# A change to a kernel

A Trainium2 kernel in raw Bass for eight cores. Each change is traced through the code before it is run; then its result is given, and at the end why.

## The kernel

This version passes the check below. Parts that the changes do not touch are left out, as marked.

~~~python
from contextlib import ExitStack
from concourse import mybir
F32 = mybir.dt.float32
F32R = mybir.dt.float32r
ALU = mybir.AluOpType
ACT = mybir.ActivationFunctionType
P = 128
CORES = 8
ALL_GRAPHS = 16
B = ALL_GRAPHS // CORES
N, D, H = 512, 384, 12
HD = D // H
GH = P // HD
G = H // GH
C = N // P
HALF = N // 2
BLOCKS = 2 * G
WAVES = G * C
# ... lines 19 to 21 left out
WORK = 4
# ... lines 23 to 25 left out
DMA = 16
# ... lines 27 to 29 left out
PARTS = {"x": 1, "q": 1, "k": 2, "v": 2, "n": 1, "w": 1, "r": 1}
FREED_AFTER = {"t": 1, "x": 2, "q": 2, "k": 3, "v": 3, "n": 2, "r": 2, "w": 2}
FIRST_STEPS = [("q", 0), ("k", 0), 0, 1, 2, 3]
# ... lines 33 to 63 stand in the diff
    def __init__(self, layer, graph):
        self.layer, self.graph = layer, graph
    def before(self):
        return Unit(self.layer, self.graph - 1) if self.graph or not self.layer else Unit(0, B - 1)
LAST = Unit(1, B - 1)
class Signal:
    def __init__(self, sem, layer0=1, layer1=None):
        self.sem = sem
        self.per = (layer0, layer0 if layer1 is None else layer1)
    def at(self, unit, count):
        return unit.graph * self.per[unit.layer] + unit.layer * B * self.per[0] + count
    def begun(self, unit, count):
        return self.at(unit, count) > 0
def is_last(unit):
    return unit.layer == LAST.layer and unit.graph == LAST.graph
def place(t):
    wave = t // GH
# ... lines 81 to 87 stand in the diff
    return t - swaps_until(unit, t)
def two_layer_graph_attention(nc, x, x_turned, adj, wq0, wk0, wv0, bv0, wo0, bo0,
                              wq1, bq1, wk1, bk1, wv1, bv1, beta, out):
    with ExitStack() as ctx:
        def sb(name, shape, dt=F32):
            return ctx.enter_context(nc.sbuf_tensor(name, [P] + shape, dt))
        def signal(name, layer0=1, layer1=None):
            return Signal(ctx.enter_context(nc.semaphore(name)), layer0, layer1)
# ... lines 96 to 109 left out
        bias = sb("bias", [C, N])
        x_rows = sb("x_rows", [B, C, D])
        scratch = sb("scratch", [C, D])
        v_new = scratch
        out_rows = scratch
        spread = scratch[:].rearrange("p c d -> p (c d)").rearrange("p (g q) -> p g q", g=G)
        xT_hi = sb("xT_hi", [G, N], F32R)
        xT_lo = sb("xT_lo", [G, N], F32R)
# ... lines 118 to 132 stand in the diff
        var_eps = sb("var_eps", [C])
        rstd = sb("rstd", [C])
        ps_s = ctx.enter_context(nc.psum_tensor("ps_s", [P, GH, N], F32))
        ps_work = ctx.enter_context(nc.psum_tensor("ps_work", [P, WORK, N], F32))
# ... lines 137 to 142 left out
        w_pool_hi, w_pool_out = signal("w_pool_hi"), signal("w_pool_out")
# ... lines 144 to 147 left out
        xin_loaded = [signal(f"xin_loaded{i}") for i in range(B)]
        raw_loaded = signal("raw_loaded", 2 * DMA)
        scored = signal("scored", SLOTS_OF_UNIT)
        maxed = signal("maxed", SLOTS_OF_UNIT)
        expd = signal("expd", SLOTS_OF_UNIT)
# ... lines 153 to 159 stand in the diff
        spread_out = signal("spread_out", G, 0)
        bias_masked = signal("bias_masked", 0, C)
        bias_out = signal("bias_out", C)
        v_placed = signal("v_placed", G)
        att_hi_out, att_lo_out = signal("att_hi_out", G, 0), signal("att_lo_out", G, 0)
# ... lines 165 to 174 left out
        job_ready = {kind: signal(f"{kind}_ready", *counts) for kind, counts in per_job.items()}
        job_hi = {kind: signal(f"{kind}_hi_out", *per_job[kind]) for kind in "x"}
        job_out = {kind: signal(f"{kind}_out", *per_job[kind]) for kind in "qkvnr"}
        job_out |= {"w": summed, "x": signal("x_out", G, G)}
        def nodes(t, unit):
            return t[unit.graph].rearrange("(c p) d -> p c d", p=P)
        def features(t):
# ... lines 182 to 188 stand in the diff
        q_raw = wide(x_rows[:, 1].rearrange("p c d -> p (c d)")[:, 0:G * D])
        k_raw = wide(oT[:].rearrange("p g n -> p (g n)")[:, 0:G * D])
        one, rest, every = slice(0, P), slice(P, D), slice(0, D)
        q_scale = (float(D) ** -0.5, float(HD) ** -0.5)
# ... lines 193 to 196 left out
        def parts_of(i):
            _, m, columns, landed, factor = pieces[i]
# ... lines 199 to 205 left out
        def jobs_in(slot, own, post, nxt):
            whose_unit = {"own": own, "post": post, "next": nxt}
            return [(kind, whose_unit[whose], i, slot - start)
                    for kind, whose, i, start in SCHEDULES[own.layer, own.graph] if start <= slot < start + PARTS[kind]]
        def jobs_done(slot, own, post, nxt):
            return [(kind, unit, i) for kind, unit, i, part in jobs_in(slot, own, post, nxt)
                    if part == PARTS[kind] - 1]
# ... lines 213 to 223 stand in the diff
            taken, until, holder = {}, [0] * WORK, [None] * WORK
            def take(kind, unit, i, freed):
                seat = min(range(WORK), key=lambda n: until[n])
                taken[key(kind, unit, i)] = seat, holder[seat]
                until[seat], holder[seat] = freed, (kind, unit, i)
            for n, step in enumerate(first_steps()):
                if not isinstance(step, int):
                    take(*step, n - 100)
            slots_before = [0]
            def unit(own, post, nxt):
                for slot in range(SLOTS_OF_UNIT):
# ... lines 235 to 249 stand in the diff
        def coming(slot, own, nxt):
            unit, t = (own, slot + GH) if slot + GH < SLOTS_OF_UNIT else (nxt, slot + GH - SLOTS_OF_UNIT)
            return None if unit is None else (unit, t)
        seat_of = seats()
        def seat(kind, unit, i):
            return ps_work[:, seat_of[key(kind, unit, i)][0]]
        def seat_left(kind, unit, i):
            before = seat_of[key(kind, unit, i)][1]
            if before is None:
                return None
# ... lines 260 to 267 stand in the diff
            def load_weight(i):
                source, _, columns, landed, _ = pieces[i]
                sp.dma_start(landed[:, :, columns], features(source)[:, :, columns]).then_inc(w_loaded[i].sem, DMA)
            def load_raw_weight(i):
                if i > SECOND_PIECES:
                    sp.wait_ge(w_pool_out.sem, i - FIRST_PIECES)
                load_weight(i)
            def load_adj(unit, half):
                if bias_out.begun(unit, 2 * half):
                    sp.wait_ge(bias_out.sem, bias_out.at(unit, 2 * half))
                sp.dma_start(adj_raw, nodes(adj, unit)[:, 2 * half:2 * half + 2, :]).then_inc(raw_loaded.sem, DMA)
            def load_xin(graph):
                sp.dma_start(x_rows[:, graph], nodes(x, Unit(0, graph))).then_inc(xin_loaded[graph].sem, DMA)
            def store(unit):
# ... lines 282 to 299 stand in the diff
                if starting:
# ... lines 301 to 307 stand in the diff
                if switching:
                    sp.wait_ge(bias_out.sem, bias_out.at(own, C))
# ... lines 310 to 334 stand in the diff
            for t in range(G):
                sp.dma_start(xT_raw[:, t], x_turned[0, P * t:P * t + P]).then_inc(xT_loaded[t].sem, DMA)
            load_adj(first, 0)
            for i in (2, 3, 4):
                load_weight(i)
            sp.dma_start(bv_row[:, 0, :], bv0.partition_broadcast(P)).then_inc(setup_loaded.sem, DMA)
            sp.dma_start(bv_row[:, 1, :], bv1.partition_broadcast(P)).then_inc(setup_loaded.sem, DMA)
            sp.dma_start(bo_row[:], bo0.partition_broadcast(P)).then_inc(setup_loaded.sem, DMA)
            sp.dma_start(beta_col[:], beta.partition_broadcast(P)).then_inc(setup_loaded.sem, DMA)
            sp.dma_start(bq_col[:], bq1.rearrange("(g p) -> p g", p=P),
                         allow_slow_non_contiguous=True).then_inc(setup_loaded.sem, DMA)
            sp.dma_start(bk_col[:], bk1.rearrange("(g p) -> p g", p=P),
                         allow_slow_non_contiguous=True).then_inc(setup_loaded.sem, DMA)
# ... lines 348 to 351 left out
            sp.wait_ge(stored.sem, B * C * DMA)
        @block.gpsimd
        def _(pool):
# ... lines 355 to 381 left out
            def make_bias(unit, c):
                raw_rows, to = adj_raw[:, c % 2, :], bias[:, c, :]
                before, covered = unit.before(), GH * (WAVES - C + c + 1)
# ... lines 385 to 388 left out
                if unit.layer == 0:
                    pool.tensor_tensor(to, raw_rows, raw_rows, ALU.add).then_inc(bias_out.sem, 1)
                else:
                    pool.tensor_scalar(to, raw_rows, 0.0, MASKED, ALU.is_le, ALU.mult).then_inc(bias_masked.sem, 1)
            def att_lo_part(unit, g):
                pool.wait_ge(att_hi_out.sem, att_hi_out.at(unit, g + 1))
                pool.tensor_tensor(attT_lo[:, g, :], oT[:, g, :], attT_hi[:, g, :].bitcast(F32),
                                   ALU.subtract).then_inc(att_lo_out.sem, 1)
            def add_output_bias(unit):
                rows = x_rows[:, unit.graph]
                pool.wait_ge(xin_loaded[unit.graph].sem, DMA)
                pool.tensor_tensor(rows, rows, bo_row[:, None, :].to_broadcast([P, C, D]), ALU.add)\
                    .then_inc(bo_added.sem, 1)
            def add_residual(unit, chunks):
                rows = x_rows[:, unit.graph]
                for c in chunks:
                    pool.wait_ge(job_out["n"].sem, job_out["n"].at(unit, c + 1))
                    pool.tensor_tensor(rows[:, c, :], out_rows[:, c, :], rows[:, c, :], ALU.add)\
                        .then_inc(summed.sem, 1)
            def invert_deviation(unit, done, chunks):
                pool.wait_ge(var_out.sem, var_out.at(unit, done))
                pool.tensor_tensor(rstd[:, chunks], var_eps[:, chunks], pow_col[:, chunks], ALU.pow)\
                    .then_inc(rstd_out.sem, 1)
            def spread_inverse(unit, g):
# ... lines 413 to 427 stand in the diff
                switching = nxt is not None and nxt.layer != own.layer
                if post is None:
                    for c in range(2, C):
# ... lines 431 to 438 left out
                elif post.layer == 0:
                    pool.wait_ge(v_placed.sem, v_placed.at(own, G))
# ... lines 441 to 466 left out
            pool.affine_select(out=ident[:], in_=ident[:], compare_op=ALU.not_equal, fill=1.0, base=0,
                               pattern=[[-1, P]], channel_multiplier=1).then_inc(setup_pool.sem, 1)
            for c in range(2):
                make_bias(Unit(0, 0), c)
            split_weight(3)
            split_weight(4)
# ... lines 473 to 479 stand in the diff
        def _(pe):
            def products(ps, a, b, part, of):
                terms = [(s, m, t) for s, m in ((a[0], b[0]), (a[0], b[1]), (a[1], b[0])) for t in range(G)]
                size = -(-len(terms) // of)
                for k, (s, m, t) in enumerate(terms):
                    if k // size == part:
                        mm = pe.matmul(ps, s(t), m(t), start=(k == 0), stop=(k == len(terms) - 1))
                return mm
            def cols(tile, *at):
                lead, (a, b) = at[:-1], at[-1]
                return lambda t: tile[(slice(None), *lead, t, slice(a, b))]
            def first_query_product(ps_job):
# ... lines 492 to 498 left out
                for t in range(G):
                    pe.wait_ge(job_out["x"].sem, t + 1)
                    mm = pe.matmul(ps_job, w_hi[:, 0, t, 0:P], xT_lo[:, t, :], start=False, stop=(t == G - 1))
                return mm
            def job(kind, unit, i, part, ps_job):
                of = PARTS[kind]
                w, xT = (w_hi, w_lo), (xT_hi, xT_lo)
                if kind == "x":
                    if i == 0:
                        pe.wait_ge(normed.sem, normed.at(Unit(0, unit.graph), C))
                    for c in range(C):
                        mm = pe.transpose(ps_job[:, P * c:P * c + P], x_rows[:, unit.graph, c, P * i:P * i + P],
                                          ident[:])
                elif kind in "qk":
                    m = "qk".index(kind)
                    if kind == "q" and i == unit.layer == unit.graph == 0:
                        mm = first_query_product(ps_job)
                    else:
                        pe.wait_ge(job_out["x"].sem, job_out["x"].at(unit, G))
                        if unit.layer or i:
                            pe.wait_ge(w_pool_out.sem, 5 + m if unit.layer else 1 + m)
                        else:
                            pe.wait_ge(first_lo_out.sem, 1 + m)
                        mm = products(ps_job, [cols(t, m, (P * i, P * i + P)) for t in w],
                                      [cols(t, (0, N)) for t in xT], part, of)
                elif kind == "v":
                    if i == 0 and part == 0:
                        pe.wait_ge(job_out["x"].sem, job_out["x"].at(unit, G))
                        weights_split, count = (w_pool_out, 4) if unit.layer else (first_lo_out, 3)
                        pe.wait_ge(weights_split.sem, count)
                    mm = products(ps_job[:, 0:D], [cols(t, (P * i, P * i + P)) for t in xT],
# ... lines 530 to 536 stand in the diff
                    pe.wait_ge(spread_out.sem, spread_out.at(unit, i + 1))
                    for c in range(C):
                        mm = pe.transpose(ps_job[:, P * c:P * c + P], spread[:, i, P * c:P * c + P], ident[:])
                elif kind == "w":
                    if i == 0:
                        pe.wait_ge(w_pool_out.sem, 3)
                        pe.wait_ge(att_lo_out.sem, att_lo_out.at(unit, G))
                    mm = products(ps_job[:, 0:D], [cols(t, (P * i, P * i + P)) for t in (attT_hi, attT_lo)],
                                  [cols(t, (0, D)) for t in (wo_hi, wo_lo)], part, of)
                if part == of - 1:
                    mm.then_inc(job_ready[kind].sem, 1)
            def wait_for_seat(kind, unit, i):
                left = seat_left(kind, unit, i)
                if left is not None:
                    pe.wait_ge(*left)
# ... lines 552 to 555 left out
            def score(unit, wave):
                g, c = wave // C, wave % C
                if c == 0:
                    pe.wait_ge(job_out["q"].sem, job_out["q"].at(unit, g + 1))
                    pe.wait_ge(job_out["k"].sem, job_out["k"].at(unit, g + 1))
                for t in range(GH * wave, GH * wave + GH):
# ... lines 562 to 565 left out
                    pe.matmul(ps_s[:, t % GH, :], q_sb[rows, g, P * c:P * c + P], k_sb[rows, g, :], start=True,
                              stop=True, tile_position=(HD * h, 0)).then_inc(scored.sem, 1)
            def turn(unit, t):
                wait_for_seat("t", unit, t)
                pe.wait_ge(expd.sem, expd.at(unit, t + 1))
                to = seat("t", unit, t)
                for kc in range(C):
# ... lines 573 to 596 stand in the diff
                    if scoring is not None and slot % GH == 0:
# ... lines 598 to 607 stand in the diff
            for step in first_steps():
                if step == 0:
                    score(Unit(0, 0), 0)
                elif not isinstance(step, int):
# ... lines 612 to 619 stand in the diff
        def _(act):
            def split_weight(i):
                hi, _, landed, factor = parts_of(i)
                act.wait_ge(w_loaded[i].sem, DMA)
                act.activation(hi, landed, ACT.Copy, scale=factor).then_inc(first_hi_out.sem, 1)
            def job(kind, unit, i):
# ... lines 626 to 628 left out
                act.wait_ge(job_ready[kind].sem, job_ready[kind].at(unit, i + 1))
                if kind == "v":
                    if i == 0 and v_placed.begun(unit, 0):
                        act.wait_ge(v_placed.sem, v_placed.at(unit, 0))
# ... lines 633 to 635 left out
                        elif post.graph >= 0:
                            act.wait_ge(job_ready["r"].sem, job_ready["r"].at(post, G))
                    act.activation(v_new[:, i, :], ps_job[:, 0:D], ACT.Copy).then_inc(job_out["v"].sem, 1)
                    return
                if kind == "x":
                    act.activation(xT_hi[:, i, :], ps_job, ACT.Copy).then_inc(job_hi[kind].sem, 1)
                    return
                before, to, col = unit.before(), *{"q": (q_sb, bq_col), "k": (k_sb, bk_col)}[kind]
                if scored.begun(before, GH * C * (i + 1)):
                    act.wait_ge(scored.sem, scored.at(before, GH * C * (i + 1)))
                if unit.layer:
                    done = act.activation(to[:, i, :], ps_job, ACT.Identity, bias=col[:, i:i + 1])
                else:
                    done = act.activation(to[:, i, :], ps_job, ACT.Copy)
                done.then_inc(job_out[kind].sem, 1)
            def att_hi_part(unit, own, g):
                act.wait_ge(job_ready["k"].sem, job_ready["k"].at(own, G))
                act.wait_ge(job_out["r"].sem, job_out["r"].at(unit, g + 1))
                act.activation(attT_hi[:, g, :], oT[:, g, :], ACT.Copy).then_inc(att_hi_out.sem, 1)
            def exponentials(unit, t):
                b, _, _, c, h = place(t)
                if t % (2 * GH) == 0:
                    if inverted.begun(unit, b - RING + 1):
                        act.wait_ge(inverted.sem, inverted.at(unit, b - RING + 1))
                act.wait_ge(maxed.sem, maxed.at(unit, t + 1))
                act.activation(probs[:, t // GH % HELD, t % GH, :], minus_s[:, t // GH % HELD, t % GH, :], ACT.Exp,
# ... lines 662 to 683 stand in the diff
                        for todo in jobs_done(slot - 1, own, post, nxt):
# ... lines 685 to 695 stand in the diff
                    if scoring is not None:
                        exponentials(*scoring)
            split_weight(0)
            split_weight(1)
            for t in range(G):
                act.wait_ge(xT_loaded[t].sem, DMA)
                act.activation(xT_hi[:, t, :], xT_raw[:, t, :], ACT.Copy).then_inc(xT_first_hi.sem, 1)
# ... lines 703 to 707 left out
                    job(*step)
            act.wait_ge(first_lo_out.sem, 3)
# ... lines 710 to 716 stand in the diff
                dve.sem_inc(waits_carried.sem, 1)
            def split_weight(i):
# ... lines 719 to 726 left out
            def maxima(unit, t):
                b, g, half, c, h = place(t)
                if t % GH == 0 and g == 0:
                    dve.wait_ge(bias_out.sem, bias_out.at(unit, 2 * half + c + 1))
# ... lines 731 to 735 left out
            def invert(unit, b):
                g, half = b // 2, b % 2
                at = (slice(None), slice(2 * half, 2 * half + 2), slice(GH * g, GH * g + GH))
                dve.wait_ge(expd.sem, expd.at(unit, 2 * GH * (b + 1)))
                before = unit.before()
                if b == 0 and not before.layer and before.graph >= 0:
# ... lines 742 to 750 stand in the diff
                                         ALU.mult).then_inc(inverting.sem, 1)
                dve.wait_ge(inverting.sem, inverting.at(unit, 3 * b + 3))
# ... lines 753 to 763 stand in the diff
                dve.wait_ge(summed.sem, summed.at(unit, c + 1))
                dve.bn_stats(stats[:, c, :], x_rows[:, unit.graph, c, :]).then_inc(stats_out.sem, 1)
            def job(kind, unit, i):
                if kind in "vqk":
                    return
                ps_job = seat(kind, unit, i)
                if kind == "x":
                    dve.wait_ge(job_hi[kind].sem, job_hi[kind].at(unit, i + 1))
                    dve.tensor_tensor(xT_lo[:, i, :], ps_job, xT_hi[:, i, :].bitcast(F32),
                                      ALU.subtract).then_inc(job_out[kind].sem, 1)
                    return
                dve.wait_ge(job_ready[kind].sem, job_ready[kind].at(unit, i + 1))
                if kind == "n":
                    if i % 2 == 0:
                        dve.wait_ge(inverted.sem, inverted.at(unit, BLOCKS - 1 + i // 2))
                    if i == 0:
# ... lines 780 to 792 stand in the diff
                        dve.wait_ge(bo_added.sem, bo_added.at(unit, 1))
                    rows = x_rows[:, unit.graph, i, :]
                    dve.tensor_tensor(rows, ps_job[:, 0:D], rows, ALU.add).then_inc(summed.sem, 1)
                    row_stats(unit, i)
            def layer_norm_mean(unit, first, end):
                dve.wait_ge(stats_out.sem, stats_out.at(unit, end))
                carry_wait()
                for c in range(first, end):
                    dve.bn_aggr(mean_var[:, c, :], stats[:, c, :]).then_inc(mean_out.sem, 1)
                dve.wait_ge(mean_out.sem, mean_out.at(unit, end))
                dve.tensor_scalar(var_eps[:, first:end], mean_var[:, first:end, 1], LN_EPS, None, ALU.add)\
                    .then_inc(var_out.sem, 1)
            def layer_norm(unit, c, done=1):
                dve.wait_ge(rstd_out.sem, rstd_out.at(unit, done))
# ... lines 807 to 809 left out
            def add_last_residual(c):
                dve.wait_ge(job_out["n"].sem, job_out["n"].at(LAST, c + 1))
# ... lines 812 to 841 left out
            for t in range(G):
                dve.wait_ge(xT_first_hi.sem, t + 1)
                dve.tensor_tensor(xT_lo[:, t, :], xT_raw[:, t, :], xT_hi[:, t, :].bitcast(F32),
                                  ALU.subtract).then_inc(job_out["x"].sem, 1)
# ... lines 846 to 849 left out
                else:
                    job(*step)
# ... lines 852 to 865 stand in the diff
_INS = ["x", "x_turned", "adj", "L0_gnn_Wq", "L0_gnn_Wk", "L0_gnn_Wv", "L0_gnn_bv", "L0_gnn_Wo", "L0_gnn_bo",
        "L1_gnn_Wq", "L1_gnn_bq", "L1_gnn_Wk", "L1_gnn_bk", "L1_gnn_Wv", "L1_gnn_bv", "L1_gnn_beta"]
# ... lines 868 to 881 left out
        for core in range(CORES):
# ... lines 883 to 889 left out
~~~

## The check

Each version is built for the chip and then run in the instruction-level simulator with its race detector on. The run must end, and the outputs must be finite and agree with the reference within bounds. A version can fail by a data race, a semaphore race, a deadlock, NaN or inf, wrong values, a read of memory that it has not written, or a refusal by the build. The simulator fills memory that was never written with NaN and refuses most reads of bytes that still belong to an earlier tile.

## Change 1, to the kernel above

~~~diff
--- before.py
+++ after.py
@@ -33,31 +33,31 @@
 SCHEDULES = {
     (0, 0): [
         ("v", "own", 0, 0), ("v", "own", 1, 2), ("q", "own", 1, 4), ("v", "own", 2, 5), ("k", "own", 1, 7),
-        ("v", "own", 3, 8), ("q", "own", 2, 12), ("k", "own", 2, 15), ("q", "next", 0, 27), ("k", "next", 0, 30),
-        ("v", "next", 0, 31), ("v", "next", 1, 34), ("k", "next", 1, 40), ("q", "next", 1, 42),
-        ("v", "next", 2, 45), ("v", "next", 3, 45)],
+        ("v", "own", 3, 8), ("q", "own", 2, 13), ("k", "own", 2, 17), ("q", "next", 0, 25), ("k", "next", 0, 28),
+        ("v", "next", 0, 32), ("v", "next", 1, 35), ("v", "next", 2, 38), ("q", "next", 1, 40),
+        ("v", "next", 3, 42), ("k", "next", 1, 45)],
     (0, 1): [
-        ("r", "post", 0, 7), ("q", "own", 2, 8), ("r", "post", 1, 9), ("k", "own", 2, 10),
-        ("r", "post", 2, 11), ("w", "post", 0, 16), ("w", "post", 1, 16), ("w", "post", 2, 17),
-        ("w", "post", 3, 18), ("x", "next", 0, 27), ("x", "next", 1, 28), ("x", "next", 2, 29),
-        ("q", "next", 0, 32), ("k", "next", 0, 33), ("v", "next", 0, 35), ("v", "next", 1, 37),
-        ("v", "next", 2, 41), ("v", "next", 3, 41), ("q", "next", 1, 43), ("k", "next", 1, 45)],
+        ("q", "own", 2, 5), ("r", "post", 0, 9), ("r", "post", 1, 10), ("k", "own", 2, 11), ("r", "post", 2, 13),
+        ("w", "post", 0, 18), ("w", "post", 1, 20), ("w", "post", 2, 21),
+        ("w", "post", 3, 22), ("x", "next", 0, 31), ("x", "next", 1, 32), ("x", "next", 2, 33),
+        ("q", "next", 0, 34), ("k", "next", 0, 36), ("v", "next", 0, 38), ("v", "next", 1, 40),
+        ("v", "next", 2, 41), ("v", "next", 3, 43), ("q", "next", 1, 44), ("k", "next", 1, 45)],
     (1, 0): [
-        ("r", "post", 0, 7), ("r", "post", 1, 8), ("q", "own", 2, 9), ("k", "own", 2, 9), ("r", "post", 2, 12),
-        ("w", "post", 0, 16), ("w", "post", 1, 17), ("w", "post", 2, 18), ("w", "post", 3, 19),
-        ("x", "next", 0, 27), ("x", "next", 1, 28), ("x", "next", 2, 29), ("q", "next", 0, 32),
-        ("k", "next", 0, 32), ("v", "next", 0, 35), ("v", "next", 1, 36), ("v", "next", 2, 39),
-        ("q", "next", 1, 39), ("v", "next", 3, 42), ("k", "next", 1, 45)],
+        ("q", "own", 2, 5), ("r", "post", 0, 9), ("r", "post", 1, 10), ("k", "own", 2, 11), ("r", "post", 2, 13),
+        ("w", "post", 0, 18), ("w", "post", 1, 20), ("w", "post", 2, 21), ("w", "post", 3, 22),
+        ("x", "next", 0, 31), ("x", "next", 1, 32), ("x", "next", 2, 33), ("q", "next", 0, 34),
+        ("k", "next", 0, 36), ("v", "next", 0, 38), ("v", "next", 1, 40), ("v", "next", 2, 41),
+        ("v", "next", 3, 43), ("q", "next", 1, 44), ("k", "next", 1, 45)],
     (1, 1): [
-        ("n", "post", 0, 7), ("n", "post", 1, 8), ("n", "post", 2, 9), ("n", "post", 3, 11),
-        ("q", "own", 2, 14), ("k", "own", 2, 16), ("n", "own", 0, 46), ("n", "own", 1, 46)],
+        ("q", "own", 2, 5), ("k", "own", 2, 9), ("n", "post", 0, 14), ("n", "post", 1, 16), ("n", "post", 2, 18),
+        ("n", "post", 3, 20)],
 }
-SPLIT_ATTENDED = (12, 13, 14)
+SPLIT_ATTENDED = (14, 15, 16)
 BIAS_SLOTS = (36, 40, 44, 47)
-NORM_SLOT = (21, 14)
-NORMED_SLOT = (23, 24)
-WEIGH_AT = (5, 5, 5, 5)
-O_COPY_AT = 7
+NORM_SLOT = (25, 23)
+NORMED_SLOT = (27, 32)
+WEIGH_AT = (8, 10)
+O_COPY_AT = 12
 HEADS = ((2, 3, 0, 1), (0, 1, 2, 3))
 SWAPPED = 2
 class Unit:
@@ -81,7 +81,15 @@
     block, c = wave // 2, wave % 2
     return block, block // 2, block % 2, c, HEADS[c][t % GH]
 def swapped_on_dve(unit, t):
-    return t % GH < SWAPPED and not (is_last(unit) and t // (2 * GH) == BLOCKS - 1)
+    return t % GH < SWAPPED and moves(unit, t // (GH * C))
+def moves(unit, g):
+    return not (is_last(unit) and g == G - 1)
+def nth_group(unit, g):
+    return G * (B * unit.layer + unit.graph) + g
+def chunk_of(h, half, swapped):
+    return 2 * half + ((h < SWAPPED) if swapped else (h >= SWAPPED))
+def row_of(h, half):
+    return GH * half + (h + SWAPPED) % GH
 def swaps_until(unit, t):
     return sum(swapped_on_dve(unit, n) for n in range(t))
 def turns_until(unit, t):
@@ -118,15 +126,18 @@
         attT_hi, attT_lo = xT_hi, xT_lo
         q_sb = sb("q_sb", [G, N])
         k_sb = sb("k_sb", [G, N])
-        v_sb = sb("v_sb", [G, C, P])
+        v_sb = sb("v_sb", [G + 1, C, P])
         minus_s = sb("minus_s", [HELD, GH, N])
         probs = minus_s
-        probsT = sb("probsT", [2, C, 2, GH, C, HD])
-        swapped = sb("swapped", [2, C, 2 * SWAPPED, C, HD])
+        turned_probs = sb("turned_probs", [2, C, GH, 2, P])
+        moved_probs = sb("moved_probs", [C, 2 * GH, C, HD])
+        swapped = sb("swapped", [2, C, 2 * GH, C, HD])
+        late_probs = swapped[:, nth_group(LAST, G - 1) % 2].rearrange("p k r c q -> p (k r c q)")\
+            .rearrange("p (c h e q) -> p c h e q", c=C, h=GH, e=2)
         minus_max = sb("minus_max", [RING, 2, GH])
         sums = sb("sums", [RING, 2, GH])
         live_row = sb("live_row", [C, H])
-        rinv = sb("rinv", [C, H])
+        rinv = sb("rinv", [B, C, H])
         oT = sb("oT", [G, N])
         stats = sb("stats", [C, 6])
         mean_var = sb("mean_var", [C, 2])
@@ -153,7 +164,7 @@
         turned = signal("turned", SLOTS_OF_UNIT // 2)
         turned_out = signal("turned_out", SLOTS_OF_UNIT // 2)
         swap_out = signal("swap_out", SLOTS_OF_UNIT // 2)
-        moved = [signal(f"moved{i}", G * C * C * DMA) for i in range(2)]
+        moved = [signal(f"moved{i}") for i in range(2)]
         o_ready, o_out = signal("o_ready", BLOCKS), signal("o_out", BLOCKS)
         inverting = signal("inverting", 3 * BLOCKS, 0)
         inverted = signal("inverted", BLOCKS)
@@ -182,7 +193,7 @@
             return t.rearrange("(t p) n -> p t n", p=P)
         def wide(tile):
             return tile.rearrange("p (t n) -> p t n", t=G)
-        first_raw = probsT[:].rearrange("p b a e h c q -> p (b a e h c q)")
+        first_raw = turned_probs[:].rearrange("p b c h e q -> p (b c h e q)")
         xT_raw = wide(first_raw[:, 0:G * N])
         v_raw = wide(first_raw[:, G * N:G * N + G * D])
         xT_next_raw = wide(scratch[:].rearrange("p c d -> p (c d)"))
@@ -213,11 +224,11 @@
         def first_steps():
             return [step if step in range(GH) else (step[0], Unit(0, 0), step[1]) for step in FIRST_STEPS]
         def last_jobs():
-            return [("n", LAST, i) for i in range(C // 2, C)]
-        def weighed_at(slot, own, post):
-            if slot > 2 * GH:
-                return own, slot // (2 * GH) - 1
-            return None if post is None else (post, BLOCKS - 1)
+            return [("n", LAST, i) for i in range(C)]
+        def weighed_at(slot, own, post, at):
+            if slot >= GH * C:
+                return (own, slot // (GH * C) - 1) if slot % (GH * C) == at else None
+            return (post, G - 1) if post is not None and slot == at else None
         def key(kind, unit, i):
             return kind, unit.layer, unit.graph, i
         def seats():
@@ -235,15 +246,15 @@
                     now = slots_before[0] + slot
                     if not swapped_on_dve(own, slot):
                         take("t", own, slot, now + FREED_AFTER["t"])
-                    weighed = weighed_at(slot, own, post)
-                    if slot % (2 * GH) == WEIGH_AT[0] and weighed is not None:
+                    weighed = weighed_at(slot, own, post, WEIGH_AT[0])
+                    if weighed is not None:
                         take("o", *weighed, now - WEIGH_AT[0] + O_COPY_AT + 0.9)
                     for kind, its_unit, i, part in jobs_in(slot, own, post, nxt):
                         if part == 0:
                             take(kind, its_unit, i, now + FREED_AFTER[kind])
                 slots_before[0] += SLOTS_OF_UNIT
             units(unit)
-            take("o", LAST, BLOCKS - 1, slots_before[0] + 1)
+            take("o", LAST, G - 1, slots_before[0] + 1)
             for n, (kind, its_unit, i) in enumerate(last_jobs()):
                 take(kind, its_unit, i, slots_before[0] + 2 + n)
             return taken
@@ -260,8 +271,9 @@
             kind, unit, i = before
             if kind == "t":
                 return turned_out.sem, turned_out.at(unit, turns_until(unit, i + 1))
-            done = o_out if kind == "o" else job_out[kind]
-            return done.sem, done.at(unit, i + 1)
+            if kind == "o":
+                return o_out.sem, o_out.at(unit, 2 * (i + 1))
+            return job_out[kind].sem, job_out[kind].at(unit, i + 1)
         block = ctx.enter_context(nc.Block())
         @block.sync
         def _(sp):
@@ -282,18 +294,18 @@
                 for c in range(C):
                     sp.wait_ge(normed.sem, normed.at(unit, c + 1))
                     sp.dma_start(out[unit.graph, P * c:P * c + P], x_rows[:, unit.graph, c]).then_inc(stored.sem, DMA)
-            def move_block(unit, b):
-                if is_last(unit) and b == BLOCKS - 1:
+            def move_group(unit, g):
+                if not moves(unit, g):
                     return
-                sp.wait_ge(swap_out.sem, swap_out.at(unit, swaps_until(unit, 2 * GH * (b + 1))))
-                if o_ready.begun(unit, b - 1):
-                    sp.wait_ge(o_ready.sem, o_ready.at(unit, b - 1))
-                to = probsT[:, b % 2].rearrange("p a e h c q -> p a (e h c q)")
+                parity = nth_group(unit, g) % 2
+                sp.wait_ge(swap_out.sem, swap_out.at(unit, 2 * GH * (g + 1)))
+                if o_ready.begun(unit, 2 * g):
+                    sp.wait_ge(o_ready.sem, o_ready.at(unit, 2 * g))
                 for a in range(C):
                     for kq in range(C):
-                        sp.dma_start(to[HD * kq:HD * kq + HD, a, SWAPPED * P:3 * SWAPPED * P],
-                                     swapped[HD * a:HD * a + HD, b % 2, kq].rearrange("p h c q -> p (h c q)"))\
-                            .then_inc(moved[b % 2].sem, DMA)
+                        sp.dma_start(moved_probs[HD * kq:HD * kq + HD, a].rearrange("p r c q -> p (r c q)"),
+                                     swapped[HD * a:HD * a + HD, parity, kq].rearrange("p r c q -> p (r c q)"))\
+                            .then_inc(moved[parity].sem, DMA)
             def unit(own, post, nxt):
                 starting = post is None
                 switching = nxt is not None and nxt.layer != own.layer
@@ -301,7 +313,6 @@
                     sp.wait_ge(w_pool_out.sem, 1)
                     sp.wait_ge(first_lo_out.sem, 1)
                     load_weight(5)
-                move_block(own, 0)
                 if starting:
                     sp.wait_ge(v_placed.sem, v_placed.at(own, G))
                     sp.dma_start(xT_next_raw, features(x_turned[1])).then_inc(xT_next_loaded.sem, DMA)
@@ -310,25 +321,23 @@
                     load_raw_weight(6)
                 elif nxt is not None:
                     load_adj(nxt, 0)
-                move_block(own, 1)
+                if not starting:
+                    move_group(post, G - 1)
+                move_group(own, 0)
                 if starting:
                     sp.wait_ge(w_pool_out.sem, 3)
                     load_xin(1)
                 if switching:
                     load_raw_weight(7)
-                move_block(own, 2)
-                if switching:
                     load_raw_weight(8)
-                move_block(own, 3)
+                move_group(own, 1)
                 if post is not None and post.layer:
                     store(post)
-                if switching:
-                    sp.wait_ge(w_pool_out.sem, 6)
-                    load_adj(nxt, 0)
-                move_block(own, 4)
                 if nxt is not None:
+                    if switching:
+                        sp.wait_ge(w_pool_out.sem, 6)
+                        load_adj(nxt, 0)
                     load_adj(nxt, 1)
-                move_block(own, 5)
             first = Unit(0, 0)
             load_weight(0)
             load_weight(1)
@@ -413,15 +422,15 @@
                 pool.wait_ge(inverted.sem, inverted.at(unit, 2 * g + 2))
                 at = (slice(None), slice(None), slice(GH * g, GH * g + GH), None)
                 pool.tensor_tensor(spread[:, g].rearrange("p (c h d) -> p c h d", c=C, h=GH),
-                                   rinv[at].to_broadcast([P, C, GH, HD]), live_row[at].to_broadcast([P, C, GH, HD]),
+                                   rinv[:, unit.graph][at].to_broadcast([P, C, GH, HD]), live_row[at].to_broadcast([P, C, GH, HD]),
                                    ALU.mult).then_inc(spread_out.sem, 1)
             def place_values(unit, g):
                 pool.wait_ge(job_out["v"].sem, job_out["v"].at(unit, C))
-                before = unit.before()
-                if o_ready.begun(before, 2 * g + 2):
-                    pool.wait_ge(o_ready.sem, o_ready.at(before, 2 * g + 2))
+                n = nth_group(unit, g)
+                if n > G:
+                    pool.wait_ge(o_ready.sem, 2 * (n - G))
                 cols = slice(P * g, P * g + P)
-                pool.tensor_tensor(v_sb[:, g], v_new[:, :, cols],
+                pool.tensor_tensor(v_sb[:, n % (G + 1)], v_new[:, :, cols],
                                    bv_row[:, unit.layer, None, cols].to_broadcast([P, C, P]),
                                    ALU.add).then_inc(v_placed.sem, 1)
             def unit(own, post, nxt):
@@ -473,7 +482,6 @@
             pool.wait_ge(setup_loaded.sem, 6 * DMA)
             pool.tensor_scalar(bq_col[:], bq_col[:], q_scale[1], None, ALU.mult).then_inc(setup_scaled.sem, 1)
             units(unit)
-            add_residual(LAST, range(C // 2))
             invert_deviation(LAST, 1, slice(0, C // 2))
             invert_deviation(LAST, 2, slice(C // 2, C))
         @block.tensor
@@ -530,7 +538,7 @@
                                   [cols(t, 2, (0, D)) for t in w], part, of)
                 elif kind == "n":
                     if i % 2 == 0:
-                        pe.wait_ge(o_out.sem, o_out.at(unit, BLOCKS - 1 + i // 2))
+                        pe.wait_ge(o_out.sem, o_out.at(unit, BLOCKS - 1 + i // 2 if is_last(unit) else BLOCKS))
                     for g in range(G):
                         mm = pe.transpose(ps_job[:, P * g:P * g + P], oT[:, g, P * i:P * i + P], ident[:])
                 elif kind == "r":
@@ -573,24 +581,40 @@
                     mm = pe.transpose(to[:, P * kc:P * kc + P], probs[:, t // GH % HELD, t % GH, P * kc:P * kc + P],
                                       ident[:])
                 mm.then_inc(turned.sem, 1)
-            def weigh_values(unit, b, kc):
-                g, half = b // 2, b % 2
-                if half == 0 and kc == 0:
+            def value(g, kc, h):
+                return v_sb[:, g % (G + 1), kc, HD * h:HD * h + HD]
+            def sum_at(unit, g, h):
+                return seat("o", unit, g)[HD * h:HD * h + HD].rearrange("p (e c q) -> p e c q", e=2, c=2)
+            def weigh_turned(unit, g):
+                pe.wait_ge(v_placed.sem, v_placed.at(unit, g + 1))
+                pe.wait_ge(turned_out.sem, turned_out.at(unit, turns_until(unit, GH * C * (g + 1))))
+                wait_for_seat("o", unit, g)
+                for kc in range(C):
+                    for h in range(GH):
+                        mm = pe.matmul(sum_at(unit, g, h)[:, :, chunk_of(h, 0, False)], value(nth_group(unit, g), kc, h),
+                                       turned_probs[:, nth_group(unit, g) % 2, kc, h], start=(kc == 0),
+                                       stop=(kc == C - 1))
+                mm.then_inc(o_ready.sem, 1)
+            def weigh_moved(unit, g):
+                n = nth_group(unit, g)
+                pe.wait_ge(moved[n % 2].sem, C * C * DMA * (n // 2 + 1))
+                for kc in range(C):
+                    for h in range(GH):
+                        of = moved_probs[:].rearrange("p a (e r) c q -> p e r c a q", e=2)
+                        mm = pe.matmul(sum_at(unit, g, h)[:, :, chunk_of(h, 0, True)], value(nth_group(unit, g), kc, h),
+                                       of[:, :, row_of(h, 0), kc], start=(kc == 0), stop=(kc == C - 1))
+                mm.then_inc(o_ready.sem, 1)
+            def weigh_late(unit, g, half):
+                if half == 0:
                     pe.wait_ge(v_placed.sem, v_placed.at(unit, g + 1))
-                if kc == 0:
-                    end = 2 * GH * (b + 1)
-                    pe.wait_ge(turned_out.sem, turned_out.at(unit, turns_until(unit, end)))
-                    if not (is_last(unit) and b == BLOCKS - 1):
-                        pe.wait_ge(moved[b % 2].sem, moved[b % 2].at(unit, C * C * DMA * (b // 2 + 1)))
-                    wait_for_seat("o", unit, b)
-                to = seat("o", unit, b)
-                for h in range(GH):
-                    mm = pe.matmul(to[HD * h:HD * h + HD, HALF * half:HALF * half + HALF],
-                                   v_sb[:, g, kc, HD * h:HD * h + HD],
-                                   probsT[:, b % 2, :, :, h, kc, :].rearrange("p a e q -> p e a q"),
-                                   start=(kc == 0), stop=(kc == C - 1))
-                if kc == C - 1:
-                    mm.then_inc(o_ready.sem, 1)
+                    wait_for_seat("o", unit, g)
+                pe.wait_ge(turned_out.sem, turned_out.at(unit, turns_until(unit, GH * C * g + 2 * GH * (half + 1))))
+                for of, swapped_set in ((turned_probs[:, nth_group(unit, g) % 2], False), (late_probs, True)):
+                    for kc in range(C):
+                        for h in range(GH):
+                            mm = pe.matmul(sum_at(unit, g, h)[:, half, chunk_of(h, 0, swapped_set)], value(nth_group(unit, g), kc, h),
+                                           of[:, kc, h, half], start=(kc == 0), stop=(kc == C - 1))
+                mm.then_inc(o_ready.sem, 1)
             def unit(own, post, nxt):
                 for slot in range(SLOTS_OF_UNIT):
                     scoring = coming(slot, own, nxt)
@@ -598,10 +622,10 @@
                         score(scoring[0], scoring[1] // GH)
                     if not swapped_on_dve(own, slot):
                         turn(own, slot)
-                    weighed = weighed_at(slot, own, post)
-                    if weighed is not None:
-                        for kc in [kc for kc, at in enumerate(WEIGH_AT) if at == slot % (2 * GH)]:
-                            weigh_values(*weighed, kc)
+                    for weigh, at in zip((weigh_turned, weigh_moved), WEIGH_AT):
+                        weighed = weighed_at(slot, own, post, at)
+                        if weighed is not None:
+                            weigh(*weighed)
                     for todo in jobs_in(slot, own, post, nxt):
                         side_job(*todo)
             pe.wait_ge(setup_pool.sem, 6)
@@ -612,8 +636,8 @@
                     for part in range(PARTS[step[0]]):
                         side_job(*step, part)
             units(unit)
-            for kc in range(C):
-                weigh_values(LAST, BLOCKS - 1, kc)
+            for half in range(2):
+                weigh_late(LAST, G - 1, half)
             for todo in last_jobs():
                 side_job(*todo, 0)
         @block.scalar
@@ -662,22 +686,27 @@
                                bias=minus_max[:, b % RING, c, h:h + 1], scale=-1.0,
                                accum_out=sums[:, b % RING, c, h:h + 1]).then_inc(expd.sem, 1)
             def turned_copy(unit, t):
-                b, _, _, c, h = place(t)
-                if o_ready.begun(unit, b - 1):
-                    act.wait_ge(o_ready.sem, o_ready.at(unit, b - 1))
+                b, g, half, c, h = place(t)
+                late = t % GH < SWAPPED
+                if late:
+                    n = nth_group(unit, g)
+                    act.wait_ge(moved[n % 2].sem, C * C * DMA * (n // 2))
+                elif o_ready.begun(unit, 2 * g - 3):
+                    act.wait_ge(o_ready.sem, o_ready.at(unit, 2 * g - 3))
                 act.wait_ge(turned.sem, turned.at(unit, turns_until(unit, t + 1)))
-                act.activation(probsT[:, b % 2, :, c, h], seat("t", unit, t).rearrange("p (c a q) -> p a c q", c=C, a=C),
+                to = late_probs if late else turned_probs[:, nth_group(unit, g) % 2]
+                act.activation(to[:, :, h, half], seat("t", unit, t).rearrange("p (c q) -> p c q", c=C),
                                ACT.Copy).then_inc(turned_out.sem, 1)
-            def o_copy(unit, b):
-                g, half = b // 2, b % 2
+            def o_copy(unit, g, halves=slice(0, 2)):
                 before = unit.before()
-                act.wait_ge(o_ready.sem, o_ready.at(unit, b + 1))
+                act.wait_ge(o_ready.sem, o_ready.at(unit, 2 * g + halves.stop))
                 if before.layer and g == 0:
-                    act.wait_ge(job_ready["n"].sem, job_ready["n"].at(before, 2 * half + 2))
-                elif not before.layer and half == 0 and att_lo_out.begun(before, g + 1):
+                    act.wait_ge(job_ready["n"].sem, job_ready["n"].at(before, C))
+                elif not before.layer and att_lo_out.begun(before, g + 1):
                     act.wait_ge(att_lo_out.sem, att_lo_out.at(before, g + 1))
-                cols = slice(HALF * half, HALF * half + HALF)
-                act.activation(oT[:, g, cols], seat("o", unit, b)[:, cols], ACT.Copy).then_inc(o_out.sem, 1)
+                cols = slice(HALF * halves.start, HALF * halves.stop)
+                act.activation(oT[:, g, cols], seat("o", unit, g)[:, cols], ACT.Copy)\
+                    .then_inc(o_out.sem, halves.stop - halves.start)
             def unit(own, post, nxt):
                 for slot in range(SLOTS_OF_UNIT):
                     if slot:
@@ -685,11 +714,9 @@
                             job(*todo)
                     if post is not None and post.layer == 0 and slot in SPLIT_ATTENDED:
                         att_hi_part(post, own, SPLIT_ATTENDED.index(slot))
-                    if slot % (2 * GH) == O_COPY_AT:
-                        if slot > 2 * GH:
-                            o_copy(own, slot // (2 * GH) - 1)
-                        elif post is not None:
-                            o_copy(post, BLOCKS - 1)
+                    weighed = weighed_at(slot, own, post, O_COPY_AT)
+                    if weighed is not None:
+                        o_copy(*weighed)
                     if not swapped_on_dve(own, slot):
                         turned_copy(own, slot)
                     scoring = coming(slot, own, nxt)
@@ -710,7 +737,8 @@
             act.wait_ge(w_pool_out.sem, 2)
             act.wait_ge(setup_scaled.sem, 1)
             units(unit)
-            o_copy(LAST, BLOCKS - 1)
+            for half in range(2):
+                o_copy(LAST, G - 1, slice(half, half + 1))
         @block.vector
         def _(dve):
             def carry_wait():
@@ -742,9 +770,9 @@
                     dve.wait_ge(spread_out.sem, spread_out.at(before, G))
                 s, m = sums[:, b % RING], minus_max[:, b % RING]
                 if unit.layer:
-                    dve.reciprocal(rinv[at], s).then_inc(inverted.sem, 1)
+                    dve.reciprocal(rinv[:, unit.graph][at], s).then_inc(inverted.sem, 1)
                     return
-                dve.reciprocal(rinv[at], s).then_inc(inverting.sem, 1)
+                dve.reciprocal(rinv[:, unit.graph][at], s).then_inc(inverting.sem, 1)
                 dve.tensor_scalar(live_row[at], s, float(N), None, ALU.is_equal).then_inc(inverting.sem, 1)
                 dve.wait_ge(inverting.sem, inverting.at(unit, 3 * b + 2))
                 dve.scalar_tensor_tensor(live_row[at], m, 0.0, live_row[at], ALU.is_equal,
@@ -753,11 +781,12 @@
                 dve.tensor_scalar(live_row[at], live_row[at], -1.0, 1.0, ALU.mult, ALU.add)\
                     .then_inc(inverted.sem, 1)
             def swap(unit, t):
-                b, _, _, c, _ = place(t)
-                if t % (2 * GH) == 0 and moved[b % 2].begun(unit, C * C * DMA * (b // 2)):
-                    dve.wait_ge(moved[b % 2].sem, moved[b % 2].at(unit, C * C * DMA * (b // 2)))
+                _, g, half, c, h = place(t)
+                n = nth_group(unit, g)
+                if t % (C * GH) == 0 and n >= 2:
+                    dve.wait_ge(moved[n % 2].sem, C * C * DMA * (n // 2))
                 dve.wait_ge(expd.sem, expd.at(unit, t + 1))
-                dve.transpose(swapped[:, b % 2, :, SWAPPED * c + t % GH].rearrange("p k c q -> p c k q"),
+                dve.transpose(swapped[:, n % 2, :, row_of(h, half)].rearrange("p k c q -> p c k q"),
                               probs[:, t // GH % HELD, t % GH, :].rearrange("p (c k q) -> p c k q", c=C, k=C))\
                     .then_inc(swap_out.sem, 1)
             def row_stats(unit, c):
@@ -780,13 +809,12 @@
                         dve.wait_ge(v_placed.sem, v_placed.at(unit, G if is_last(unit) else 2 * G))
                     dve.tensor_tensor(out_rows[:, i, :].rearrange("p (h d) -> p h d", h=H),
                                       ps_job[:, 0:D].rearrange("p (h d) -> p h d", h=H),
-                                      rinv[:, i, :, None].to_broadcast([P, H, HD]),
+                                      rinv[:, unit.graph, i, :, None].to_broadcast([P, H, HD]),
                                       ALU.mult).then_inc(job_out["n"].sem, 1)
                     if i and not is_last(unit):
                         row_stats(unit, i - 1)
                 elif kind == "r":
-                    if i == G - 1:
-                        dve.wait_ge(o_out.sem, o_out.at(unit, BLOCKS))
+                    dve.wait_ge(o_out.sem, o_out.at(unit, 2 * (i + 1)))
                     dve.tensor_tensor(oT[:, i, :], ps_job, oT[:, i, :], ALU.mult).then_inc(job_out["r"].sem, 1)
                 elif kind == "w":
                     if i == 0:
@@ -852,14 +880,12 @@
             units(unit)
             invert(LAST, BLOCKS - 1)
             half = C // 2
-            for c in range(half):
-                row_stats(LAST, c)
-            layer_norm_mean(LAST, 0, half)
-            for c, todo in enumerate(last_jobs(), start=half):
+            for c, todo in enumerate(last_jobs()):
                 job(*todo)
                 add_last_residual(c)
-            for c in range(half, C):
                 row_stats(LAST, c)
+                if c == half - 1:
+                    layer_norm_mean(LAST, 0, half)
             layer_norm_mean(LAST, half, C)
             for c in range(C):
                 layer_norm(LAST, c, done=1 + c // half)
~~~

### Trace

1. Hunks in order.
 - Constants: SCHEDULES, SPLIT_ATTENDED (14,15,16), NORM_SLOT, NORMED_SLOT, WEIGH_AT (8,10), O_COPY_AT 12.
 - Helpers: `moves`, `nth_group`, `chunk_of`, `row_of`.
 - SBUF: `v_sb` has 4 group slots; `probsT` becomes `turned_probs` and `moved_probs`; `swapped` doubles; `late_probs` is a view of `swapped`; `rinv` is per graph.
 - Semaphores: `moved[i]` counts absolutely; `o_out` is raised by 2 per group copy.
 - Seats: one PSUM bank per group "o" instead of one per block.
 - SP: `move_group` replaces `move_block`. Pool: the ring in `place_values`; `add_residual(LAST)` is dropped.
 - PE: `weigh_turned`, `weigh_moved`, `weigh_late`. ACT: `turned_copy`, `o_copy` by halves. DVE: `swap`, `rinv`, the `r` wait, the tail.

2. Space. `v_sb` grows 2048 bytes, `probsT` at 32768 becomes 32768 + 16384, `swapped` goes from 16384 to 32768, `rinv` from 192 to 384. Growth is 35008 bytes per partition. HELD and the tensors of lines 96 to 109 are left out, so the total cannot be formed. It remains a risk.

3. Geometry of the moved half. `swapped_on_dve` takes t % 4 < 2: heads 2,3 at c=0 and 0,1 at c=1. `chunk_of(h, 0, True)` gives 1 for h<2 and 0 otherwise; the False form gives the complement. `row_of` maps 2,3,0,1 to 0,1,2,3, plus 4 per half. DVE writes key q, block k, chunk c; the DMA takes partitions 32a of block kq to partitions 32kq, slot a. `of[:, :, row, kc]` then reads (e, a, q), 256 elements, query 32a+q. The sums fill all four 128-column pieces. Correct.

4. `moved` counts. Each group issues 16 DMAs of 16, 256 in all. Group n raises `moved[n % 2]` to 256*(n//2+1). n=0: 256; n=5: 768; n=10: 1536. PE waits for exactly these. Could group n+2 mix with n? Its DMAs need `swap_out` at 8*(g+1), and `swap` first waits `moved[n % 2] >= 256*(n//2)` at t % 16 == 0, with n >= 2. They are separated. `late_probs` is half 1; its wait is 1280, the end of group 9, so that closes too.

5. Single `moved_probs`. SP waits `o_ready.at(unit, 2 * g)`, all weighing of earlier groups. For n=1 that is 2, for n=3 it is 6. Safe. In SP, `load_adj(nxt, 0)` stands before `move_group(post, 2)`: it needs the own bias, made by slot 47 of the unit before, which needs, besides the maxima, adjacency loads that SP issues earlier. No cycle is seen in the printed lines.

6. `turned_probs` reuse. ACT waits `o_ready.at(unit, 2 * g - 3)`, that is 2n-3, the turned half of group n-2. The raw inputs laid over elements 0 to 2687 stay in buffer 0 as before, and ACT waits `first_lo_out` 3 and `w_pool_out` 2 before the units. `v_sb` reuse: n=4 waits for 2, group 0 done; n=11 waits for 16, group 7 done. Both agree with a ring of four.

7. Can a job take the "o" seat between slots 8 and 10, so that PE waits on a copy it has not fed? The seat is held until base+12.9. A job taken by slot 9 ends by 12 at the latest, so three other seats never all exceed 12.9. Unit (0,1), slot 40: v0 ends 41, v1 43, one seat is free, "o" 44.9. Slot 41 takes the free seat, 42 takes v0's, 43 takes two ending at 43, and only slot 46 takes the "o" seat, after ACT's copy in slot 44. No deadlock.

8. `rinv` and `oT`. `invert(unit, 0)` still waits `spread_out(before, G)` for `live_row` in layer 0; in layer 1 the two graphs use separate `rinv`. `r` waits `o_out` 2*(i+1). `o_copy` of LAST, g=0 waits for four `n` transposes, the last at slot 20; the copy is at 28. Those hold.

9. `o_out` raised by 2. `.then_inc(o_out.sem, halves.stop - halves.start)` gives 2 on an ACT instruction. The Trainium skill's overview says compute semaphores increment by 1. Whether the builder enforces it is not shown by any line. The counts are consistent: 6 per unit, and LAST ends 2, 4, 5, 6. An open risk, not a finding.

10. Accumulation flags in an "o" bank. Head h has its own quadrant. `weigh_turned` finishes kc 0 to 3 before `weigh_moved` opens with start. The second start clears bits only; finished columns keep their data, as the Trainium skill's PSUM page states. Normal groups are copied after both: `o_ready` 2g+2. Good.

11. The tail. PE runs
 `for half in range(2): weigh_late(LAST, G - 1, half)`.
 Both halves write `sum_at(unit, g, h)[:, half, ...]`, which is `seat("o", unit, g)`: one bank, columns 0-255 then 256-511. Half 0 raises `o_ready` to at(LAST, 5) = 23. ACT runs `o_copy(LAST, G - 1, slice(half, half + 1))`, whose wait is `o_ready.at(unit, 2 * g + halves.stop)`, also 23 for half 0. It then reads `seat("o", unit, g)[:, cols]`, columns 0-255, all 128 partitions.

12. What holds PE's half 1 off that bank meanwhile? `wait_for_seat` is under `if half == 0`. The only wait for half 1 is `turned_out` through slot 47. ACT issues every `turned_copy` of LAST before its first tail `o_copy`, so that wait does not depend on the copy. No PE wait on `o_out` comes before the `n` jobs. PE's 32 matmuls of half 1 therefore follow half 0 directly while ACT reads the same bank in the same four quadrants.

13. Do disjoint columns help? The PSUM page says no: TensorE writing and ScalarE reading one bank and quadrant at once collide whatever the addresses. In the old code each block took its seat on its own, `seat("o", unit, b)`, so where ACT's copy of one half and PE's sums of the next lay in one seat, `wait_for_seat` guarded them. Taking one seat for the whole group removed that for the only group copied half by half.

14. The rest of the tail. `n` 0 waits `o_out` 5 and reads oT columns below 256; `n` 2 waits 6. DVE adds the residual itself and then takes statistics. `add_last_residual` is partly left out; nothing printed contradicts it.

15. Forecast. The strongest fault is the unordered access in one PSUM bank between ACT's `o_copy(LAST, 2, half 0)` and PE's `weigh_late(LAST, 2, 1)`. It is met on any schedule where PE continues at once. The build risks, SBUF total and increment by 2, would come earlier but are not established. The detector is expected to report the bank conflict.

Verdict before the run: it fails with a data race (chance of passing: 24 in 100).

### Result

The version failed with a data race.

~~~text
PsumBankConflict: PSUM bank conflict (core 0): Activation READ(ps_work) and the earlier PE WRITE(ps_work) both use PSUM bank 4, partitions 0-31, and nothing orders them: the earlier instruction is PE instruction #1497 and engine Activation is only synchronized with PE instructions through #1484.
Prior Instruction I-2609 :  PE Matmult out=[dt.float32@ps_work_set+256:[[2048, 32], [1, 128]]] in=[dt.float32@turned_probs_set+7296:[[8192, 128], [1, 128]], dt.float32@v_sb_set+1920:[[2048, 128], [1, 32]]] start_tensor_calc=False stop_tensor_calc=True tile_size=(128, 32) tile_position=(0, 0) 
Current Instruction I-3528 : ACT Activation wait:S[o_ready]>=23 out=[dt.float32@oT_set+1024:[[1536, 128], [1, 256]]] in=[dt.float32@ps_work_set:[[2048, 128], [1, 256]], 0, 1, 0] func=ActivationFunctionType.Copy  update:S[o_out]++1
~~~

## Trying a fix

Steps 11 to 13 found it. Bank 4 is seat 0 of `ps_work`; PE #1497, at +256, is half 1's matmul for h=0, kc=3. Activation's `o_ready` >= 23 covers only half 0, through #1484. Half 1 must wait for half 0's `o_out`.

~~~diff
--- before.py
+++ after.py
@@ -609,4 +609,6 @@
                     pe.wait_ge(v_placed.sem, v_placed.at(unit, g + 1))
                     wait_for_seat("o", unit, g)
+                else:
+                    pe.wait_ge(o_out.sem, o_out.at(unit, 2 * g + half))
                 pe.wait_ge(turned_out.sem, turned_out.at(unit, turns_until(unit, GH * C * g + 2 * GH * (half + 1))))
                 for of, swapped_set in ((turned_probs[:, nth_group(unit, g) % 2], False), (late_probs, True)):
~~~

For half 1 the new wait is `o_out.at(LAST, 5)` = 23, raised by half 0's copy. That copy needs `o_ready` 23 from half 0 and turned copies already issued, so no cycle forms. ACT's second copy waits for 24, after half 1. The `n` jobs use other seats or wait for 24. Normal groups copy only after both sums. The main risk is a fault hidden in the tail's left-out residual lines. Chance of passing: 86 in 100.

The patched version passed the check.

The pass confirms that half 1's wait on `o_out` orders its matmuls behind ACT's read of half 0, and that the added wait closes no cycle; the patched version was not run on a chip. It cures the fault. It gives up the overlap of half 1's matmuls with half 0's copy, which one seat forbids; a seat for each half would allow it. The rest of the change is kept.

## Why change 1 failed

Two engines need an order for each PSUM bank and 32-partition quadrant, even on disjoint columns; that is the rule of the Trainium skill's PSUM page. Before the change each half took its seat on its own, and `wait_for_seat` guarded each seat's reuse.

A chip would be harmed too when the accesses overlap (not run): the PSUM page reports PSUM_COLLISION, status 1004, and mostly wrong data for the reader.

The trace in hindsight. The forecast was right, and steps 11 to 13 decided it. The pass with one added wait bears them out.

Two doubts from steps 2 and 9 close: the failing version built and reached the race detector, so the SBUF total and the ACT increment by 2 were accepted there. The increment on a chip is not run. Step 2 rested on left-out sizes, and step 14 on a partly left-out `add_last_residual`; the patched version keeps both unchanged and passes. The trace named no second fault, and the run showed none.

To carry over. When a change merges accumulators that had separate PSUM seats, check each place that still evacuates by parts: where the two parts share a bank and a 32-partition quadrant, the next part's matmuls need an order against the read of the earlier part even when the columns are disjoint.
